# A change to a kernel

A Trainium2 kernel in raw Bass. Each change is traced through the code before it is run; then its result is given, and at the end why.

## The inputs

From the reference program:

~~~python
kernel_name = 'mk_adaln_ffn_d2_seqx_r8_699d55'
~~~

The reference program's inputs, by name, type and shape:

~~~text
x: float32 [128, 32, 512]
itok_B_8_3872: int32 [128]
itok_B_6_15: int32 [128]
L0_cond_log_dt: float32 [32]
L0_cond_C: float32 [32, 64, 2]
L0_cond_log_A_real: float32 [32, 64]
L0_cond_A_imag: float32 [32, 64]
L0_cond_D: float32 [32]
L0_ffn_W_base: float32 [512, 512]
L0_ffn_b_base: float32 [512]
L0_ffn_W_gate: float32 [8, 512]
L0_ffn_W_thr: float32 [512]
L0_ffn_b_thr: float32 [1]
L0_ffn_A_w: float32 [8, 16, 512]
L0_ffn_B_w: float32 [8, 512, 16]
L1_cond_base_weight: float32 [512, 512]
L1_cond_base_bias: float32 [512]
L1_cond_lora_A_w: float32 [32, 16, 512]
L1_cond_lora_B_w: float32 [32, 512, 16]
L1_ffn_gate_w: float32 [1792, 512]
L1_ffn_gate_su: float32 [1792, 4]
L1_ffn_gate_sv: float32 [4, 512]
L1_ffn_up_w: float32 [1792, 512]
L1_ffn_up_su: float32 [1792, 4]
L1_ffn_up_sv: float32 [4, 512]
L1_ffn_down_w: float32 [512, 1792]
L1_ffn_down_su: float32 [512, 4]
L1_ffn_down_sv: float32 [4, 1792]
~~~

## The kernel

This version passes the check below. Parts that the changes do not touch are left out, as marked.

~~~python
from contextlib import ExitStack
import math
import concourse.bass as bass
from concourse import mybir
F32 = mybir.dt.float32
F32R = mybir.dt.float32r
I32 = mybir.dt.int32
U32 = mybir.dt.uint32
ALU = mybir.AluOpType
ACT = mybir.ActivationFunctionType
AX = mybir.AxisListType
P = 128
BATCH, SEQ, DIM = 128, 32, 512
KD = DIM // P
# ... lines 15 to 17 left out
AGW = EXPERTS * RANK0 + EXPERTS + 2
ADAPTERS, RANK1 = 32, 16
# ... lines 20 to 25 stand in the diff
LA, LC = 16, 32
NPH = LA + LA + LC + 2
NDEC = LA + LC
HQ = 8
# ... lines 30 to 37 left out
H_BANK = ((3, 0), (1, 2))
Z_BANK = (((3, 1), (0, 2)), ((2, 2), (3, 2)))
def wait(eng, sem, value):
    if isinstance(value, int) and value <= 0:
        return
    eng.wait_ge(sem, value)
def build(nc, t):
    ctx = ExitStack()
    with ctx:
        def sem(name):
            return ctx.enter_context(nc.semaphore(name))
        def sb(name, shape, dt=F32, scope=ctx):
            return scope.enter_context(nc.sbuf_tensor(name, shape, dt))
        def ps(name, shape, scope):
            return scope.enter_context(nc.psum_tensor(name, shape, F32))
        gate_w = sb("gate_w", [P, KD, HID])
        up_w = sb("up_w", [P, KD, HID])
        down_w = sb("down_w", [P, CH, DIM])
        wstage = sb("wstage", [P, KD, DIM])
        ident = sb("ident", [P, P])
        sa = ExitStack()
        base_r = sb("base_r", [P, 2, KD, DIM], F32R, sa)
        ag_raw = sb("ag_raw", [P, KD, AGW], F32, sa)
        ag_r = sb("ag_r", [P, 2, KD, AGW], F32R, sa)
        moeb_raw = sb("moeb_raw", [P, DIM], F32, sa)
        moeb_r = sb("moeb_r", [P, 2, DIM], F32R, sa)
        mask = sb("mask", [P, DIM], F32, sa)
        bias0 = sb("bias0", [P, DIM], F32, sa)
        len_i = sb("len_i", [P, 1], I32, sa)
# ... lines 67 to 82 stand in the diff
        mult = sb("mult", [P, 3, NPH], F32, s4)
        e_in = sb("e_in", [P, 2, SEQ], F32, s4)
# ... lines 85 to 88 left out
        e_p = sb("e_p", [P, 2, SEQ], I32, s4)
# ... lines 90 to 97 left out
        decay = sb("decay", [P, SEQ, NDEC], F32, s4)
        zeros = sb("zeros", [SEQ, 2, P], F32, s4)
# ... lines 100 to 105 stand in the diff
        k_r = toep[0:LA, :, :, :].rearrange("a s t (h c) -> a s (t h) c", c=LC)
        xr = sb("xr", [P, 2, DIM], F32, sa)
        ym = sb("ym", [P, DIM], F32, sa)
# ... lines 109 to 122 stand in the diff
        sB = ExitStack()
        proj_r = sb("proj_r", [P, 2, KD, DIM], F32R, sB)
        bias1 = sb("bias1", [P, KD], F32, sB)
        blockmask = sb("blockmask", [P, UT], F32, sB)
        idx_i = sb("idx_i", [P, 2 * NG], I32, sB)
# ... lines 128 to 132 left out
        at_r = sb("at_r", [P, 2, KD, P], F32R, sB)
# ... lines 134 to 137 left out
        xt_r = [sb(f"xt_r{n}", [P, 2, KD, UT], F32R, sB) for n in range(2)]
        z_r = sb("z_r", [P, 2, KD, GT], F32R, sB)
        gate_r = [sb(f"gate_r{n}", [P, 2, KD, P], F32R, sB) for n in range(2)]
        up_r = [sb(f"up_r{n}", [P, 2, KD, P], F32R, sB) for n in range(2)]
# ... lines 142 to 147 left out
        acc = [ps(f"acc{n}", [P, DIM], pB) for n in range(GT // P)]
        bank = [ps(f"bank{n}", [P, GT], pB) for n in range(4)]
# ... lines 150 to 152 left out
        s_cst = sem("constants_in")
        s_w0 = sem("block0_weights_in")
# ... lines 155 to 170 stand in the diff
        s_red = sem("phases_reduced")
        s_sin = sem("sines")
        s_decp = sem("decay_exponents")
# ... lines 174 to 179 left out
        s_kz = sem("kernel_pad_zeroed")
# ... lines 181 to 183 left out
        s_mask = sem("mask_made")
        x_in = [sem(f"x_in{n}") for n in range(2)]
        toep_in = [sem(f"toeplitz_in{n}") for n in range(2)]
# ... lines 187 to 193 stand in the diff
        ym_done = sem("y_masked")
        ty_done = sem("y_transposed")
# ... lines 196 to 240 left out
        act_hi = sem("hidden_high")
        act_split = sem("hidden_split")
# ... lines 243 to 266 stand in the diff
                return h, h % 2, h // 2
            return 2 * i + off, off % 2, i + off // 2
        def exists(h):
# ... lines 270 to 281 stand in the diff
            return 2 * i + first, first % 2, i + first // 2
        block = ctx.enter_context(nc.Block())
        @block.sync
        def _(sp):
# ... lines 286 to 323 stand in the diff
            for part in range(2):
                dst = bass.AP(tensor=k_d.tensor, offset=part * KROW + P - 1,
# ... lines 326 to 330 left out
            def load_toep(i, off):
                h, slot, k = position(i, off)
                if exists(h):
                    wait(sp, conv_done, h - 1)
                    src = bass.AP(tensor=k_d.tensor, offset=h * (2 * KROW), ap=[[1, P], [KROW, 2], [1, DIM]])
                    sp.dma_start(toep[:, slot, :, :].bitcast(F32), src).then_inc(toep_in[slot], 16)
            def load_xr(i, off):
                h, slot, k = position(i, off)
                if exists(h):
                    wait(sp, x1_done, h - 1)
                    sp.dma_start(xr[:, slot, :], x_d[:, bass.ds(h, 1), :].rearrange("b a d -> b (a d)")
                                 ).then_inc(xr_in[slot], 16)
            def store_x1(i, off):
                h, slot, k = position(i, off)
                if exists(h):
# ... lines 346 to 352 stand in the diff
                load_xr(i, off + 1)
                store_x1(i, off - 1)
            phase_a(sp, turn)
# ... lines 356 to 361 left out
            def load_xt(g, u):
# ... lines 363 to 365 left out
                elif not isinstance(g, int) or g:
                    sp.wait_ge(full[1], 10 * g - 8)
                sp.dma_start(xt[:], x1_tok[bass.ds(s * UT, UT), :].rearrange("(t p) d -> p t d", p=P)
                             ).then_inc(xt_in, 16)
            def load_res(g):
                wait(sp, out_out, 16 * g)
                sp.dma_start(res[:], x1_tok[bass.ds(g * GT, GT), :].rearrange("(t p) d -> p t d", p=P)
                             ).then_inc(res_in, 16)
            def store_out(g):
                sp.wait_ge(out_made, g + 2)
                sp.dma_start(out_tok[bass.ds(g * GT, GT), :].rearrange("(t p) d -> p t d", p=P), res[:]
# ... lines 377 to 383 left out
            with sp.Fori(1, NG - 1) as g:
# ... lines 385 to 388 left out
            load_res(NG - 1)
            store_out(NG - 1)
# ... lines 391 to 399 stand in the diff
                return mult[:, row, n0:n1].unsqueeze(1).to_broadcast([P, hs, n1 - n0])
            for q in range(SEQ // HQ):
                hs = slice(q * HQ, (q + 1) * HQ)
                if q >= 2:
                    pool.wait_ge(s_red, q - 1)
                hi = theta_h[:, hs].bitcast(F32).unsqueeze(2).to_broadcast([P, HQ, NPH])
                lo = theta_l[:, hs].unsqueeze(2).to_broadcast([P, HQ, NPH])
                pool.tensor_tensor(ph_h[:, q % 2], hi, by_mult(0, 0, NPH, HQ), ALU.mult)
                pool.tensor_tensor(ph_l[:, q % 2], lo, by_mult(0, 0, NPH, HQ), ALU.mult).then_inc(s_prod, 1)
                pool.wait_ge(s_prod, 2 * q + 1)
                pool.tensor_tensor(ph_l[:, q % 2], ph_l[:, q % 2], by_mult(2, 0, NPH, HQ), ALU.add
                                   ).then_inc(s_prod, 1)
            pool.tensor_tensor(decay[:, :, 0:LA], rho[:].unsqueeze(2).to_broadcast([P, SEQ, LA]),
                               by_mult(0, 0, LA, SEQ), ALU.mult)
# ... lines 414 to 444 stand in the diff
            phase_a(pool, turn)
            pool.wait_ge(idx_ready, 1)
            for s in range(2 * NG):
                g, u = divmod(s, 2)
                row = bass.IndirectOffsetOnAxis(ap=idx_u[:, s:s + 1], axis=0)
# ... lines 450 to 452 left out
                wait(pool, bg_split, s)
                pool.indirect_dma_start(b_raw[:], None, t["lora_b"], row).then_inc(b_in, 16)
        @block.scalar
# ... lines 456 to 500 stand in the diff
                    act.wait_ge(thw_done, p + 1)
                    wait(act, moe_done, p - 1)
                    high(hwt_r[:, pslot, 0], ps_th[:, 0:P]).then_inc(hwt_hi, 1)
                if exists(h):
                    sm = small[:, slot]
                    act.wait_ge(sh_done, h + 1)
                    act.activation(sm[:, 16:24], sm[:, 8:16], ACT.Exp, accum_out=sm[:, 1:2])
                    act.activation(sm[:, 2:3], ps_s[:, EXPERTS * RANK0 + EXPERTS:EXPERTS * RANK0 + EXPERTS + 1],
                                   ACT.Exp, bias=nbthr[:, 1:2], scale=-1.0).then_inc(ex_done, 1)
                n, nslot, _ = position(i, off + 1)
                if exists(n):
                    act.wait_ge(ty_done, n + 1)
                    wait(act, base_done, n - 1)
                    high(yt_r[:, nslot, 0], ps_ty[:]).then_inc(yt_hi, 1)
                if not (isinstance(i, int) and 2 * i + off + 3 < 2):
                    u_high(i, off + 3)
            phase_a(act, turn)
# ... lines 518 to 520 left out
            high(proj_r[:, 0], wstage[:]).then_inc(proj_hi, 1)
            def split_gu(c):
                c, slot, _ = at_chunk(c)
                high(gate_r[slot][:, 0], gate_w[:, :, bass.ds(c * P, P)]).then_inc(gate_hi, 1)
                high(up_r[slot][:, 0], up_w[:, :, bass.ds(c * P, P)]).then_inc(up_hi, 1)
            def unit_in(g, u):
# ... lines 527 to 531 left out
                high(at_r[:, 0], bank[2][:].rearrange("p (k n) -> p k n", k=KD)).then_inc(at_hi, 1)
            def unit_b(g, u):
                act.wait_ge(b_in, 16 * (2 * g + u + 1))
                high(bg_r[:, 0], b_raw[:]).then_inc(bg_hi, 1)
            def unit_h(g, u):
                act.wait_ge(hm_made, 2 * g + u + 1)
                high(hm_r[:, 0], hm[:]).then_inc(hm_hi, 1)
            def unit_z(g, u, j):
                b, n = Z_BANK[u][j]
                act.wait_ge(full[b], 10 * g + n + 1)
                for o in range(2):
                    k = 2 * j + o
                    last = act.activation(z_r[:, 0, k, u * UT:(u + 1) * UT], bank[b][:, o * UT:(o + 1) * UT],
                                          ACT.Identity, bias=bias1[:, k:k + 1])
                last.then_inc(z_hi, 1)
            def chunk(g, c, nxt, mid=None):
# ... lines 548 to 558 left out
                high(act_r[slot][:, 0], act32[:]).then_inc(act_hi, 1)
                if nxt is not None:
                    split_gu(nxt)
            def group(g, last):
# ... lines 563 to 569 left out
                chunk(g, CH - 2, 0)
                chunk(g, CH - 1, 1, mid=lambda: unit_in(g + 1, 0))
# ... lines 572 to 587 left out
            with act.Fori(0, NG - 1) as g:
# ... lines 589 to 591 left out
        def _(dve):
            def low(out, whole, high_):
                return dve.tensor_tensor(out, whole, high_.bitcast(F32), ALU.subtract)
# ... lines 595 to 600 stand in the diff
                ins.then_inc(s_step, 1)
                dve.wait_ge(s_step, steps[0])
            def expm1(n, x):
                T, K, R, H, PW = (v[:, 0:n] for v in (e_t, e_k, e_r, e_h, e_p))
                step(dve.tensor_scalar(e_in[:, 0:n], x, -87.0, 88.0, ALU.max, ALU.min))
                x = e_in[:, 0:n]
                step(dve.tensor_scalar(T, x, LOG2E, MAGIC + 127.0, ALU.mult, ALU.add))
                step(dve.tensor_scalar(K, T, -(MAGIC + 127.0), None, ALU.add))
                step(dve.tensor_single_scalar(PW, T.bitcast(I32), 23, op=ALU.logical_shift_left))
# ... lines 610 to 622 left out
            dve.tensor_tensor(theta_l[:], theta[:], theta_h[:].bitcast(F32), ALU.subtract)
            step(dve.scalar_tensor_tensor(rho[:], ea, -1.0, dt, ALU.mult, ALU.mult))
            dve.sem_inc(s_th, 1)
            for q in range(SEQ // HQ):
                hs = slice(q * HQ, (q + 1) * HQ)
                T = ph_t[:, q % 2]
                if q >= 2:
                    dve.wait_ge(s_sin, q - 1)
                step(dve.tensor_tensor(T, theta[:, hs].unsqueeze(2).to_broadcast([P, HQ, NPH]),
                                       mult[:, 0, :].unsqueeze(1).to_broadcast([P, HQ, NPH]), ALU.mult))
                step(dve.scalar_tensor_tensor(T, T, 1.0 / (2 * math.pi),
                                              mult[:, 1, :].unsqueeze(1).to_broadcast([P, HQ, NPH]),
                                              ALU.mult, ALU.add))
                step(dve.tensor_scalar(T, T, MAGIC, None, ALU.add))
                step(dve.tensor_scalar(T, T, -MAGIC, None, ALU.add))
                dve.wait_ge(s_prod, 2 * (q + 1))
                H, L = ph_h[:, q % 2], ph_l[:, q % 2]
                step(dve.scalar_tensor_tensor(H, T, -TWO_PI_1, H, ALU.mult, ALU.add))
                step(dve.scalar_tensor_tensor(H, T, -TWO_PI_2, H, ALU.mult, ALU.add))
# ... lines 642 to 657 stand in the diff
            step(dve.scalar_tensor_tensor(em1[:], pw, -1.0, em1[:], ALU.add, ALU.add))
            dve.wait_ge(s_sin, SEQ // HQ)
# ... lines 660 to 669 left out
            step(dve.tensor_tensor(NR, NR, T0, ALU.subtract))
# ... lines 671 to 679 left out
            step(dve.tensor_tensor(T0, T0, T1, ALU.subtract))
# ... lines 681 to 687 left out
            step(dve.tensor_tensor(pfac[:], cs, AL.unsqueeze(2).to_broadcast([P, SEQ, LA]), ALU.mult))
            step(dve.tensor_tensor(pfac[:], pfac[:], sn, ALU.add))
# ... lines 690 to 700 stand in the diff
            low(ag_r[:, 1], ag_raw[:], ag_r[:, 0])
            low(moeb_r[:, 1], moeb_raw[:], moeb_r[:, 0]).then_inc(s_wsp, 1)
# ... lines 703 to 708 left out
            first = trig[0:1, :, 0:1].rearrange("a h c -> a (h c)")
            dve.tensor_tensor(first, first, dvec[0:1, :], ALU.add).then_inc(s_kc, 1)
            dve.wait_ge(s_kh, 1)
            low(k_r[:, 1], k_sb, k_r[:, 0]).then_inc(s_ks, 1)
            def u_low(i, off):
# ... lines 714 to 730 stand in the diff
                    dve.wait_ge(hwt_hi, p + 1)
                    low(hwt_r[:, pslot, 1], ps_th[:, 0:P], hwt_r[:, pslot, 0]).then_inc(hwt_done, 1)
                if exists(h):
# ... lines 734 to 742 left out
                    dve.tensor_scalar(sm[:, 8:16], ps_s[:, e0:e0 + EXPERTS], sm[:, 0:1], None, ALU.subtract
# ... lines 744 to 747 left out
                    gstep(dve.tensor_scalar(sm[:, 24:32], sm[:, 16:24], sm[:, 3:4], sm[:, 4:5],
                                            ALU.mult, ALU.subtract))
# ... lines 750 to 757 left out
                    dve.wait_ge(w_done, h + 1)
                    dve.tensor_tensor(hw[:].rearrange("p (e r) -> p e r", r=RANK0),
# ... lines 760 to 765 stand in the diff
                    wait(dve, x1_out[pslot], 16 * pk)
                    dve.tensor_tensor(x1t[:, pslot, :], ps_b[pslot][:], xr[:, pslot, :], ALU.add
                                      ).then_inc(x1_done, 1)
                n, nslot, _ = position(i, off + 1)
                if exists(n):
                    dve.wait_ge(yt_hi, n + 1)
# ... lines 772 to 777 stand in the diff
                    wait(dve, ty_done, v)
                    dve.tensor_tensor(ym[:], ps_y[:], mask[:], ALU.mult).then_inc(ym_done, 1)
            phase_a(dve, turn)
            dve.wait_ge(proj_hi, 1)
            low(proj_r[:, 1], wstage[:], proj_r[:, 0]).then_inc(proj_split, 1)
# ... lines 783 to 791 left out
            def split_gu(c, n):
                c, slot, _ = at_chunk(c)
                dve.wait_ge(gate_hi, n + 1)
                low(gate_r[slot][:, 1], gate_w[:, :, bass.ds(c * P, P)], gate_r[slot][:, 0]).then_inc(gate_split, 1)
                dve.wait_ge(up_hi, n + 1)
                low(up_r[slot][:, 1], up_w[:, :, bass.ds(c * P, P)], up_r[slot][:, 0]).then_inc(up_split, 1)
            def unit_in(g, u):
                s = 2 * g + u
                for j in range(2):
                    dve.wait_ge(xt_hi, 2 * s + j + 1)
                    low(xt_r[u][:, 1, 2 * j:2 * j + 2, :], bank[j][:].rearrange("p (k n) -> p k n", k=2),
                        xt_r[u][:, 0, 2 * j:2 * j + 2, :]).then_inc(xt_split, 1)
                dve.wait_ge(at_hi, s + 1)
                low(at_r[:, 1], bank[2][:].rearrange("p (k n) -> p k n", k=KD), at_r[:, 0]).then_inc(at_split, 1)
            def unit_b(g, u):
                s = 2 * g + u
                dve.wait_ge(bg_hi, s + 1)
                low(bg_r[:, 1], b_raw[:], bg_r[:, 0]).then_inc(bg_split, 1)
            def unit_h(g, u):
# ... lines 811 to 814 left out
                low(hm_r[:, 1], hm[:], hm_r[:, 0]).then_inc(hm_split, 1)
            def unit_z(g, u, j):
                b, n = Z_BANK[u][j]
                dve.wait_ge(z_hi, 4 * g + 2 * u + j + 1)
                for o in range(2):
                    k = 2 * j + o
                    last = dve.scalar_tensor_tensor(z_r[:, 1, k, u * UT:(u + 1) * UT],
# ... lines 822 to 824 left out
                last.then_inc(z_split, 1)
            def chunk(g, c, nxt, mid=None):
# ... lines 827 to 836 left out
                low(act_r[slot][:, 1], act32[:], act_r[slot][:, 0]).then_inc(act_split, 1)
# ... lines 838 to 841 left out
            def evacuate(g):
                dve.wait_ge(down_done, CH * (g + 1) + 2)
                dve.wait_ge(res_in, 16 * (g + 1))
                for n in range(GT // P):
                    last = dve.tensor_tensor(res[:, n, :], acc[n][:], res[:, n, :], ALU.add)
                last.then_inc(out_made, 1)
# ... lines 848 to 857 left out
            def group(g, last):
                with dve.Fori(0, CH // 2 - 1) as i:
                    chunk(g, pair(i, 0), pair(i, 2))
                    chunk(g, pair(i, 1), pair(i, 3))
                if last:
                    chunk(g, CH - 2, None)
                    chunk(g, CH - 1, None)
                    evacuate(g)
                    return
                chunk(g, CH - 2, 0)
                chunk(g, CH - 1, 1, mid=lambda: unit_in(g + 1, 0))
# ... lines 869 to 874 left out
            with dve.Fori(0, NG - 1) as g:
                group(g, False)
            group(NG - 1, True)
# ... lines 878 to 883 stand in the diff
                    for a, b in PASSES:
# ... lines 885 to 897 stand in the diff
                last = pe.matmul(ps_k[j][0:LA, hh * LC:(hh + 1) * LC], pfac[:, h, :], decay[:, h, LA:NDEC],
# ... lines 899 to 921 stand in the diff
                v, vslot, vk = position(i, off + 2)
                yt = [[yt_r[:, slot, part, j, :] for part in range(2)] for j in range(KD)]
                if exists(h):
                    pe.wait_ge(yt_done, h + 1)
# ... lines 926 to 934 stand in the diff
                    pe.wait_ge(hwt_done, p + 1)
                    split3(ps_b[pslot][:], [[hwt_r[:, pslot, part, :] for part in range(2)]],
                           [[moeb_r[:, part, :] for part in range(2)]], start=False).then_inc(moe_done, 1)
                if exists(n):
                    pe.wait_ge(ym_done, n + 1)
                    wait(pe, yt_done, n)
                    for j in range(KD):
                        last = pe.transpose(ps_ty[:, j, :], ym[:, j * P:(j + 1) * P], ident[:])
# ... lines 943 to 950 stand in the diff
                    wait(pe, ym_done, v)
                    for j in range(KD):
                        last = split3(ps_y[:, j * P:DIM], [[ut_r[:, vslot, part, j, :] for part in range(2)]],
                                      [[toep[:, vslot, part, 0:DIM - j * P] for part in range(2)]],
                                      start=j == 0, stop=j == KD - 1)
                    last.then_inc(conv_done, 1)
                if exists(h):
                    pe.wait_ge(hw_done, h + 1)
                    wait(pe, hwt_done, h)
                    pe.transpose(ps_th[:, 0:P], hw[:], ident[:]).then_inc(thw_done, 1)
            phase_a(pe, turn)
            def unit_in(g, u):
                s = 2 * g + u
                pe.wait_ge(xt_in, 16 * (s + 1))
                for j in range(2):
                    if u:
                        pe.wait_ge(xt_split, 4 * g + 1 + j)
                    elif j == 0:
                        wait(pe, silu_done, CH * g - 1)
                    else:
                        wait(pe, mul_done, CH * g)
                    for kk in range(2):
                        k = 2 * j + kk
                        for tt in range(2):
                            last = pe.transpose(bank[j][:, kk * UT + tt * P:kk * UT + (tt + 1) * P],
                                                xt[:, tt, k * P:(k + 1) * P], ident[:])
                    last.then_inc(full[j], 1)
# ... lines 978 to 980 left out
                else:
                    wait(pe, silu_done, CH * g)
                for k in range(KD):
                    last = pe.transpose(bank[2][:, k * P:(k + 1) * P], a_raw[:, k * P:(k + 1) * P], ident[:])
                last.then_inc(full[2], 1)
            def unit_h(g, u):
                b, _ = H_BANK[u]
                pe.wait_ge(xt_split, 4 * g + 2 * u + 2)
                pe.wait_ge(at_split, 2 * g + u + 1)
                if not u:
                    wait(pe, mul_done, CH * g + 1)
                split3(bank[b][:, 0:UT], [[at_r[:, part, k, :] for part in range(2)] for k in range(KD)],
                       [[xt_r[u][:, part, k, :] for part in range(2)] for k in range(KD)]).then_inc(full[b], 1)
            def unit_z(g, u, j):
                b, _ = Z_BANK[u][j]
# ... lines 996 to 1003 left out
                for o in range(2):
# ... lines 1005 to 1011 left out
                    last = split3(out, [[bg_r[:, part, c * P:(c + 1) * P] for part in range(2)]],
                                  [[hm_r[:, part, :] for part in range(2)]], start=False)
                last.then_inc(full[b], 1)
            def gate_up(g, c):
                cc, slot, _ = at_chunk(c)
                n = CH * g + cc
                z = [[z_r[:, part, k, :] for part in range(2)] for k in range(KD)]
                for w, split, b, before in ((gate_r, gate_split, 2 * slot, silu_done),
# ... lines 1020 to 1024 left out
                    else:
                        pe.wait_ge(before, n - 1 if before is silu_done else n)
                    last = split3(bank[b][:], [[w[slot][:, part, k, :] for part in range(2)] for k in range(KD)], z)
                    last.then_inc(full[b], 1)
            def down(g, c):
                cc, slot, _ = at_chunk(c)
# ... lines 1031 to 1035 left out
                for tt in range(GT // P):
                    last = split3(acc[tt][:], [[act_r[slot][:, part, tt * P:(tt + 1) * P] for part in range(2)]],
                                  [[down_r[slot][:, part, :] for part in range(2)]],
                                  start=isinstance(c, int) and c == 0, stop=isinstance(c, int) and c == CH - 1)
                last.then_inc(down_done, 1)
# ... lines 1041 to 1074 left out
def kernel(**inputs):
# ... lines 1076 to 1079 left out
    def con(v):
        return np.ascontiguousarray(v)
    def both(v):
        return np.concatenate([v.T, v.T], axis=0)
# ... lines 1084 to 1092 left out
        sign], axis=1)
# ... lines 1094 to 1100 left out
    rows = np.arange(P) // RANK1
    data = {
        "x": a["x"],
        "s4_pack": con(pack),
        "phase_table": table,
        "d_row": con(a["L0_cond_D"][None, :]),
        "ident": np.eye(P, dtype=f),
        "iota": np.arange(DIM, dtype=f),
        "lengths": con(a["itok_B_8_3872"][:, None]),
        "b_thr": a["L0_ffn_b_thr"],
        "b_base": a["L0_ffn_b_base"],
        "base_wt": con(a["L0_ffn_W_base"].T),
        "ag_wt": con(np.concatenate([a["L0_ffn_A_w"].reshape(EXPERTS * RANK0, DIM).T, a["L0_ffn_W_gate"].T,
                                     a["L0_ffn_W_thr"][:, None], np.zeros((DIM, 1), f)], axis=1)),
        "moe_bt": con(a["L0_ffn_B_w"].transpose(0, 2, 1).reshape(EXPERTS * RANK0, DIM)),
        "up_wt": con(a["L1_ffn_up_w"].T),
        "gate_wt": con(a["L1_ffn_gate_w"].T),
        "down_wt": con(a["L1_ffn_down_w"].T),
        "proj_wt": con(a["L1_cond_base_weight"].T),
        "bias1_cols": con(a["L1_cond_base_bias"].reshape(KD, P).T),
        "lora_a": con(a["L1_cond_lora_A_w"].reshape(ADAPTERS * RANK1, DIM)),
        "lora_b": con(a["L1_cond_lora_B_w"].transpose(0, 2, 1).reshape(ADAPTERS * RANK1, DIM)),
# ... lines 1123 to 1131 stand in the diff
    for name, v in data.items():
# ... lines 1133 to 1140 stand in the diff
    return r.results[0]["out_x"]
~~~

## The check

Each version is built for the chip and then run in the instruction-level simulator with its race detector on. The run must end, and the outputs must be finite and agree with the reference within bounds. A version can fail by a data race, a semaphore race, a deadlock, NaN or inf, wrong values, a read of memory that it has not written, or a refusal by the build. The simulator fills memory that was never written with NaN and refuses most reads of bytes that still belong to an earlier tile.

## Change 1, to the kernel above

~~~diff
--- before.py
+++ after.py
@@ -20,6 +20,10 @@
 HID = 1792
 CH = HID // P
 LR = 4
+GW = HID // KD
+SC_MOV = (0, HID, 2 * HID)
+SC_STAT = (2 * HID + DIM, 2 * HID + 2 * DIM, 2 * HID + 3 * DIM)
+SC_ALL = 3 * HID + 3 * DIM
 GT = 512
 NG = BATCH * SEQ // GT
 UT = 256
@@ -67,16 +71,16 @@
         len_f = sb("len_f", [P, 1], F32, sa)
         nbthr = sb("nbthr", [P, 2], F32, sa)
         xa = sb("xa", [P, 2, DIM], F32, sa)
-        um = sb("um", [P, 2, DIM], F32, sa)
+        um = sb("um", [P, 2, KD, P], F32, sa)
         ut_r = sb("ut_r", [P, 2, 2, KD, P], F32R, sa)
         small = sb("small", [P, 2, 64], F32, sa)
         hw = sb("hw", [P, P], F32, sa)
         hwt_r = sb("hwt_r", [P, 2, 2, P], F32R, sa)
-        thin_raw = [sb(f"thin_raw{m}", [P, DIM], F32, sa) for m in range(3)]
-        thin_r = [sb(f"thin_r{m}", [P, DIM], F32R, sa) for m in range(3)]
-        wide_raw = sb("wide_raw", [P, HID], F32, sa)
-        wide_r = [sb(f"wide_r{m}", [P, HID], F32R, sa) for m in range(2)]
-        scale_sb = sb("scale_sb", [P, 2, DIM], F32, sa)
+        scales_r = sb("scales_r", [P, SC_ALL], F32R, sa)
+        mask_t = sb("mask_t", [P, KD, P], F32, sa)
+        len_row = sb("len_row", [P, P], I32, sa)
+        len_rowf = sb("len_rowf", [P, P], F32, sa)
+        place = sb("place", [P, KD], F32, sa)
         dvec = sb("dvec", [P, SEQ], F32, sa)
         s4 = ExitStack()
         pack = sb("pack", [P, 6, SEQ], F32, s4)
@@ -100,6 +104,7 @@
         trig = sb("trig", [P, SEQ, NPH], F32, s4)
         ph_t, ph_h, ph_l = (gate_w[:, n, 0:2 * HQ * NPH].rearrange("p (s h n) -> p s h n", s=2, h=HQ)
                             for n in range(3))
+        scales_raw = down_w[:].rearrange("p c n -> p (c n)")[:, 0:SC_ALL]
         s4.close()
         toep = sb("toep", [P, 2, 2, DIM], F32R, sa)
         k_sb = trig[0:LA, :, 0:LC]
@@ -109,14 +114,12 @@
         yt_r = sb("yt_r", [P, 2, 2, KD, P], F32R, sa)
         x1t = sb("x1t", [P, 2, DIM], F32, sa)
         pa = ExitStack()
-        ps_tu = ps("ps_tu", [P, KD, P], pa)
         ps_y = ps("ps_y", [P, DIM], pa)
         ps_ty = ps("ps_ty", [P, KD, P], pa)
         ps_s = ps("ps_s", [P, DIM], pa)
         ps_th = ps("ps_th", [P, DIM], pa)
-        ps_w0 = ps("ps_w0", [P, DIM], pa)
+        ps_w = [ps(f"ps_w{n}", [P, DIM], pa) for n in range(2)]
         ps_b = [ps(f"ps_b{n}", [P, DIM], pa) for n in range(2)]
-        ps_w = [ps_w0, ps_b[1]]
         ps_k = [ps_y, ps_b[0]]
         pa.close()
         sa.close()
@@ -155,16 +158,12 @@
         s_w0b = sem("block0_small_weights_in")
         s_proj = sem("proj_weights_in")
         s_big = [sem(f"{n}_weights_in") for n in ("up", "down", "gate")]
-        s_thin = [sem(f"thin_scales{m}_in") for m in range(3)]
-        s_wide = [sem(f"wide_scales{m}_in") for m in range(3)]
+        s_scl = sem("scales_in")
         s_zero = sem("scales_zeroed")
         s_thi = sem("scales_high")
         s_tsp = sem("scales_split")
         s_wfull = sem("scale_tile_full")
-        s_wfree = sem("scale_tile_read")
-        s_wcopy = sem("scale_tile_copied")
         s_wmul = sem("scale_tile_applied")
-        s_gmul = sem("gate_tile_applied")
         s_step = sem("s4_vector_step")
         s_th = sem("theta_parts")
         s_prod = sem("phase_products")
@@ -187,7 +186,6 @@
         xr_in = [sem(f"x_residual_in{n}") for n in range(2)]
         x1_out = [sem(f"x1_out{n}") for n in range(2)]
         um_done = sem("x_masked")
-        tu_done = sem("u_transposed")
         ut_hi = sem("u_high")
         ut_done = sem("u_split")
         conv_done = sem("conv_done")
@@ -243,24 +241,18 @@
         down_done = sem("down_done")
         full = [sem(f"bank{n}_full") for n in range(4)]
         x_d, out_d = t["x"], t["out"]
+        x_t = t["x_t"]
         x1_d = nc.dram_tensor("x1_scratch", (BATCH, SEQ, DIM), F32, kind="Internal").ap()
         k_d = nc.dram_tensor("kernel_scratch", (SEQ, 2, KROW), F32, kind="Internal").ap()
         x1_tok = x1_d.rearrange("b h d -> (b h) d")
         out_tok = out_d.rearrange("b h d -> (b h) d")
-        GW = HID // KD
-        up_tiles = [(1, k, q) for q in range(KD) for k in range(KD)]
-        down_tiles = [(2, c, 0) for c in range(CH)]
-        gate_tiles = [(0, k, q) for q in range(KD) for k in range(KD)]
-        pool_tiles = up_tiles + down_tiles
-        wide_of = {1: 0, 2: 1, 0: 0}
-        order = {1: 0, 2: 1, 0: 2}
-        def tile_ops(tile):
-            m, a, q = tile
+        def tile_ops(m, a, q):
             if m == 2:
-                return wide_r[wide_of[m]][:, a * P:(a + 1) * P], thin_r[m][:, :], down_w[:, a, :], DIM
+                return (scales_r[:, SC_STAT[2] + a * P:SC_STAT[2] + (a + 1) * P],
+                        scales_r[:, SC_MOV[2]:SC_MOV[2] + DIM], down_w[:, a, :], DIM)
             w = gate_w if m == 0 else up_w
-            return (thin_r[m][:, a * P:(a + 1) * P], wide_r[wide_of[m]][:, q * GW:(q + 1) * GW],
-                    w[:, a, q * GW:(q + 1) * GW], GW)
+            return (scales_r[:, SC_STAT[m] + a * P:SC_STAT[m] + (a + 1) * P],
+                    scales_r[:, bass.ds(q * GW + SC_MOV[m], GW)], w[:, a, bass.ds(q * GW, GW)], GW)
         def position(i, off):
             if isinstance(i, int):
                 h = 2 * i + off
@@ -270,12 +262,14 @@
             return not isinstance(h, int) or 0 <= h < SEQ
         def phase_a(eng, turn):
             for h in range(-5, 2):
-                turn(0, h)
-            with eng.Fori(1, SEQ // 2 - 3) as i:
-                turn(i, 0)
-                turn(i, 1)
-            for h in range(SEQ - 6, SEQ + 1):
-                turn(0, h)
+                turn(0, h, [])
+            for m, first, end in ((1, 1, 5), (0, 5, 9), (None, 9, SEQ // 2 - 3)):
+                with eng.Fori(first, end) as i:
+                    for off in range(2):
+                        turn(i, off, [] if m is None else
+                             [(4 * (i - 1) + 2 * off + j, m, 2 * off + j, i - first) for j in range(2)])
+            for n, h in enumerate(range(SEQ - 6, SEQ + 1)):
+                turn(0, h, [(2 * KD * KD + 2 * n + j, 2, 2 * n + j, 0) for j in range(2)])
         def at_chunk(c):
             return (c, c % 2, c // 2) if isinstance(c, int) else c
         def pair(i, first):
@@ -286,38 +280,27 @@
             sp.dma_start(pack[:], t["s4_pack"]).then_inc(s_par, 16)
             sp.dma_start(mult[:], t["phase_table"]).then_inc(s_par, 16)
             sp.dma_start(dvec[0:1, :], t["d_row"]).then_inc(s_par, 16)
+            sp.dma_start(len_row[:], t["lengths_row"].partition_broadcast(P)).then_inc(s_cst, 16)
+            sp.dma_start(place[:], t["place"]).then_inc(s_cst, 16)
             sp.dma_start(ident[:], t["ident"]).then_inc(s_cst, 16)
             sp.dma_start(mask[:], t["iota"].partition_broadcast(P)).then_inc(s_cst, 16)
             sp.dma_start(len_i[:], t["lengths"]).then_inc(s_cst, 16)
             sp.dma_start(nbthr[:, 0:1], t["b_thr"].partition_broadcast(P)).then_inc(s_cst, 16)
-            sp.dma_start(bias0[:], t["b_base"].partition_broadcast(P)).then_inc(s_cst, 16)
-            sp.wait_ge(s_zero, 1)
-            def scales(m):
-                thin, wide = (t["scale_thin"], t["scale_wide"])
-                for q in range(4):
-                    sp.dma_start(thin_raw[m][32 * q:32 * q + LR, :], thin[m]).then_inc(s_thin[m], 16)
-                if order[m]:
-                    sp.wait_ge(s_tsp, order[m])
-                for q in range(4):
-                    sp.dma_start(wide_raw[32 * q:32 * q + LR, :], wide[m]).then_inc(s_wide[m], 16)
-            scales(1)
-            sp.dma_start(up_w[:], t["up_wt"].rearrange("(k p) i -> p k i", p=P)).then_inc(s_big[0], 16)
             def load_x(i, off):
                 h, slot, k = position(i, off)
                 if exists(h):
                     wait(sp, um_done, h - 1)
-                    sp.dma_start(xa[:, slot, :], x_d[:, bass.ds(h, 1), :].rearrange("b a d -> b (a d)")
+                    sp.dma_start(xa[:, slot, :], x_t[bass.ds(h, 1)].rearrange("a p n -> p (a n)")
                                  ).then_inc(x_in[slot], 16)
             sp.dma_start(wstage[:], t["base_wt"].rearrange("(k p) n -> p k n", p=P)).then_inc(s_w0, 16)
             sp.dma_start(ag_raw[:], t["ag_wt"].rearrange("(k p) n -> p k n", p=P)).then_inc(s_w0b, 16)
             sp.dma_start(moeb_raw[:], t["moe_bt"]).then_inc(s_w0b, 16)
-            sp.dma_start(down_w[:], t["down_wt"].rearrange("(c p) n -> p c n", p=P)).then_inc(s_big[1], 16)
             load_x(0, 0)
             load_x(0, 1)
-            scales(2)
-            sp.wait_ge(s_sin, SEQ // HQ)
-            sp.dma_start(gate_w[:], t["gate_wt"].rearrange("(k p) i -> p k i", p=P)).then_inc(s_big[2], 16)
-            scales(0)
+            sp.wait_ge(s_zero, 2)
+            for q in range(4):
+                sp.dma_start(scales_raw[32 * q:32 * q + LR, :], t["scales"]).then_inc(s_scl, 16)
+            sp.dma_start(bias0[:], t["b_base"].partition_broadcast(P)).then_inc(s_cst, 16)
             sp.wait_ge(s_kz, 1)
             sp.dma_start(k_d[:, :, 0:P - 1], zeros[:, :, 0:P - 1]).then_inc(s_kout, 16)
             sp.wait_ge(s_ks, 1)
@@ -346,7 +329,7 @@
                     sp.wait_ge(x1_done, h + 1)
                     sp.dma_start(x1_d[:, bass.ds(h, 1), :].rearrange("b a d -> b (a d)"), x1t[:, slot, :]
                                  ).then_inc(x1_out[slot], 16)
-            def turn(i, off):
+            def turn(i, off, _):
                 load_toep(i, off + 3)
                 if not (isinstance(i, int) and 2 * i + off + 5 < 2):
                     load_x(i, off + 5)
@@ -391,9 +374,7 @@
             sp.wait_ge(out_out, 16 * NG)
         @block.gpsimd
         def _(pool):
-            for m in range(3):
-                pool.memset(thin_raw[m][:], 0.0)
-            pool.memset(wide_raw[:], 0.0).then_inc(s_zero, 1)
+            pool.memset(scales_raw[:, 0:SC_STAT[0]], 0.0).then_inc(s_zero, 1)
             pool.wait_ge(s_par, 48)
             pool.wait_ge(s_th, 1)
             def by_mult(row, n0, n1, hs):
@@ -414,31 +395,33 @@
             pool.tensor_tensor(decay[:, :, LA:NDEC], rho[:].unsqueeze(2).to_broadcast([P, SEQ, LC]),
                                by_mult(0, 2 * LA, 2 * LA + LC, SEQ), ALU.mult).then_inc(s_decp, 1)
             pool.memset(zeros[:], 0.0).then_inc(s_kz, 1)
-            pool.wait_ge(s_cst, 80)
-            pool.wait_ge(s_mask, 2)
+            pool.wait_ge(s_thi, 3)
+            pool.wait_ge(s_decp, 1)
+            pool.wait_ge(s_kz, 1)
+            for n, (n0, n1, p0, p1) in enumerate(((SC_MOV[0], SC_STAT[0], 32, 64),
+                                                  (SC_MOV[0], SC_STAT[0], 96, 128),
+                                                  (SC_STAT[0], SC_ALL, 64, 128))):
+                wait(pool, s_tsp, n)
+                pool.tensor_tensor(scales_r[p0:p1, n0:n1], scales_raw[p0:p1, n0:n1],
+                                   scales_r[p0:p1, n0:n1].bitcast(F32), ALU.subtract).then_inc(s_tsp, 1)
+            pool.wait_ge(s_tsp, 3)
+            pool.wait_ge(s_mask, 1)
             def mask_x(i, off):
                 h, slot, k = position(i, off)
                 if exists(h):
-                    wait(pool, tu_done, h - 1)
+                    wait(pool, ut_done, h - 1)
                     pool.wait_ge(x_in[slot], 16 * (k + 1))
-                    back = bass.AP(tensor=um[:].tensor, offset=slot * DIM + P - 1,
-                                   ap=[[2 * DIM, P], [P, KD], [-1, P]])
-                    pool.tensor_tensor(back, xa[:, slot, :].rearrange("p (j m) -> p j m", m=P),
-                                       mask[:].rearrange("p (j m) -> p j m", m=P), ALU.mult).then_inc(um_done, 1)
+                    pool.tensor_tensor(um[:, slot], xa[:, slot].rearrange("p (j b) -> p j b", b=P), mask_t[:],
+                                       ALU.mult).then_inc(um_done, 1)
             mask_x(0, 0)
             mask_x(0, 1)
-            for n, tile in enumerate(pool_tiles):
-                _, _, w, width = tile_ops(tile)
-                pool.wait_ge(s_wcopy, n + 1)
-                if tile[1:] == (0, 0):
-                    pool.wait_ge(s_big[order[tile[0]]], 16)
-                pool.tensor_tensor(w, w, scale_sb[:, n % 2, 0:width], ALU.mult).then_inc(s_wmul, 1)
+            pool.wait_ge(s_cst, 16 * 7)
             def add_bias(i, off):
                 h, slot, k = position(i, off)
                 if exists(h):
                     pool.wait_ge(xr_in[slot], 16 * (k + 1))
                     pool.tensor_tensor(xr[:, slot, :], xr[:, slot, :], bias0[:], ALU.add).then_inc(xb_done, 1)
-            def turn(i, off):
+            def turn(i, off, _):
                 if not (isinstance(i, int) and 2 * i + off + 4 < 2):
                     mask_x(i, off + 4)
                 add_bias(i, off)
@@ -456,45 +439,38 @@
         def _(act):
             def high(out, in_):
                 return act.activation(out, in_, ACT.Copy)
-            def high_scales(m):
-                act.wait_ge(s_thin[m], 64)
-                act.wait_ge(s_wide[m], 64)
-                high(thin_r[m][:], thin_raw[m][:])
-                high(wide_r[wide_of[m]][:], wide_raw[:]).then_inc(s_thi, 1)
-            high_scales(1)
+            act.dma_start(up_w[:], t["up_wt"].rearrange("(k p) i -> p k i", p=P)).then_inc(s_big[1], 16)
+            def high_scales(n):
+                act.wait_ge(s_scl, 64)
+                n0, n1 = (0, *SC_MOV[1:], SC_ALL)[n:n + 2]
+                high(scales_r[:, n0:n1], scales_raw[:, n0:n1]).then_inc(s_thi, 1)
             for q in range(SEQ // HQ):
                 act.wait_ge(s_red, q + 1)
                 act.activation(trig[:, q * HQ:(q + 1) * HQ, :], ph_t[:, q % 2], ACT.Sin).then_inc(s_sin, 1)
+                if q < 3:
+                    high_scales(q)
+            act.wait_ge(s_sin, SEQ // HQ)
+            act.dma_start(gate_w[:], t["gate_wt"].rearrange("(k p) i -> p k i", p=P)).then_inc(s_big[0], 16)
             act.wait_ge(s_decp, 1)
             act.activation(decay[:], decay[:], ACT.Exp).then_inc(s_dec, 1)
-            high_scales(2)
             act.wait_ge(s_w0, 16)
             high(base_r[:, 0], wstage[:]).then_inc(s_whi, 1)
             act.wait_ge(s_w0b, 32)
             high(ag_r[:, 0], ag_raw[:])
             high(moeb_r[:, 0], moeb_raw[:]).then_inc(s_whi, 1)
-            def copy_scales(n):
-                _, _, _, width = tile_ops(pool_tiles[n])
-                act.wait_ge(s_wfull, n + 1)
-                wait(act, s_wmul, n - 1)
-                act.activation(scale_sb[:, n % 2, 0:width], ps_w[n % 2][:, 0:width], ACT.Copy
-                               ).then_inc(s_wcopy, 1)
-            KAT = len(pool_tiles)
-            for n in range(KAT):
-                copy_scales(n)
             act.wait_ge(s_kc, 3)
             high(k_r[:, 0], k_sb).then_inc(s_kh, 1)
             def u_high(i, off):
                 h, slot, k = position(i, off)
                 if exists(h):
-                    act.wait_ge(tu_done, h + 1)
+                    act.wait_ge(um_done, h + 1)
                     wait(act, conv_done, h - 1)
-                    high(ut_r[:, slot, 0], ps_tu[:]).then_inc(ut_hi, 1)
+                    high(ut_r[:, slot, 0], um[:, slot]).then_inc(ut_hi, 1)
             u_high(0, 0)
-            act.wait_ge(s_wfull, len(up_tiles))
-            high_scales(0)
             u_high(0, 1)
-            def turn(i, off):
+            act.wait_ge(s_tsp, 3)
+            act.dma_start(down_w[:], t["down_wt"].rearrange("(c p) n -> p c n", p=P)).then_inc(s_big[2], 16)
+            def turn(i, off, _):
                 h, slot, _ = position(i, off)
                 p, pslot, _ = position(i, off - 1)
                 if exists(p):
@@ -595,6 +571,7 @@
             dve.sem_inc(mul_done, 1)
             dve.sem_inc(act_split, 1)
             dve.sem_inc(out_made, 1)
+            dve.memset(scales_raw[:, SC_STAT[0]:SC_ALL], 0.0).then_inc(s_zero, 1)
             steps = [0]
             def step(ins):
                 steps[0] += 1
@@ -642,16 +619,6 @@
                 step(dve.tensor_tensor(H, H, L, ALU.add))
                 step(dve.scalar_tensor_tensor(H, T, -TWO_PI_3, H, ALU.mult, ALU.add))
                 dve.tensor_scalar(T, H, -PI_IN, PI_IN, ALU.max, ALU.min).then_inc(s_red, 1)
-            def low_scales(m, n):
-                dve.wait_ge(s_thi, n + 1)
-                thin = (thin_r[m], thin_raw[m])
-                wide = (wide_r[wide_of[m]], wide_raw)
-                stat, mov = (wide, thin) if m == 2 else (thin, wide)
-                dve.tensor_tensor(stat[0][64:128], stat[1][64:128], stat[0][64:128].bitcast(F32), ALU.subtract)
-                dve.tensor_tensor(mov[0][32:64], mov[1][32:64], mov[0][32:64].bitcast(F32), ALU.subtract)
-                dve.tensor_tensor(mov[0][96:128], mov[1][96:128], mov[0][96:128].bitcast(F32), ALU.subtract
-                                  ).then_inc(s_tsp, 1)
-            low_scales(1, 0)
             expm1(1, rho[:].unsqueeze(1))
             pw = e_p[:, 0, :].bitcast(F32)
             step(dve.tensor_tensor(em1[:], pw, e_h[:, 0, :], ALU.mult))
@@ -690,11 +657,14 @@
             dve.wait_ge(s_dec, 1)
             dve.tensor_tensor(pfac[:], pfac[:], decay[:, :, 0:LA], ALU.mult)
             dve.tensor_tensor(decay[:, :, LA:NDEC], decay[:, :, LA:NDEC], qs, ALU.mult).then_inc(s_fac, 1)
-            dve.wait_ge(s_cst, 80)
+            dve.wait_ge(s_cst, 16 * 7)
+            dve.tensor_copy(len_rowf[:], len_row[:])
             step(dve.tensor_copy(len_f[:], len_i[:]))
+            for j in range(KD):
+                last = dve.tensor_scalar(mask_t[:, j, :], len_rowf[:], place[:, j:j + 1], None, ALU.is_gt)
+            last.then_inc(s_mask, 1)
             dve.tensor_scalar(mask[:], mask[:], len_f[:, 0:1], None, ALU.is_lt).then_inc(s_mask, 1)
             dve.tensor_scalar(nbthr[:, 1:2], nbthr[:, 0:1], -1.0, None, ALU.mult).then_inc(s_mask, 1)
-            low_scales(2, 1)
             dve.wait_ge(s_whi, 1)
             low(base_r[:, 1], wstage[:], base_r[:, 0]).then_inc(s_wsp, 1)
             dve.wait_ge(s_whi, 2)
@@ -714,17 +684,17 @@
                 h, slot, k = position(i, off)
                 if exists(h):
                     dve.wait_ge(ut_hi, h + 1)
-                    low(ut_r[:, slot, 1], ps_tu[:], ut_r[:, slot, 0]).then_inc(ut_done, 1)
+                    low(ut_r[:, slot, 1], um[:, slot], ut_r[:, slot, 0]).then_inc(ut_done, 1)
             u_low(0, 0)
-            low_scales(0, 2)
             u_low(0, 1)
-            dve.wait_ge(s_big[2], 16)
-            for n, tile in enumerate(gate_tiles):
-                _, _, w, width = tile_ops(tile)
-                dve.wait_ge(s_wfull, len(pool_tiles) + n + 1)
-                dve.tensor_tensor(w, w, ps_w[n % 2][:, 0:width], ALU.mult).then_inc(s_gmul, 1)
+            def apply_scales(tile):
+                n, m, a, q = tile
+                _, _, w, width = tile_ops(m, a, q)
+                dve.wait_ge(s_big[m], 16)
+                dve.wait_ge(s_wfull, n + 1)
+                dve.tensor_tensor(w, w, ps_w[a % 2][:, 0:width], ALU.mult).then_inc(s_wmul, 1)
             GS = 8
-            def turn(i, off):
+            def turn(i, off, tiles):
                 h, slot, k = position(i, off)
                 p, pslot, pk = position(i, off - 1)
                 if exists(p):
@@ -760,6 +730,8 @@
                                       ps_s[:, 0:e0].rearrange("p (e r) -> p e r", r=RANK0),
                                       sm[:, 32:40].unsqueeze(2).to_broadcast([P, EXPERTS, RANK0]), ALU.mult
                                       ).then_inc(hw_done, 1)
+                if tiles:
+                    apply_scales(tiles[0])
                 if exists(p):
                     dve.wait_ge(moe_done, p + 1)
                     dve.wait_ge(xb_done, p + 1)
@@ -772,6 +744,8 @@
                     low(yt_r[:, nslot, 1], ps_ty[:], yt_r[:, nslot, 0]).then_inc(yt_done, 1)
                 if not (isinstance(i, int) and 2 * i + off + 3 < 2):
                     u_low(i, off + 3)
+                if tiles:
+                    apply_scales(tiles[1])
                 v, vslot, _ = position(i, off + 2)
                 if exists(v):
                     dve.wait_ge(conv_done, v + 1)
@@ -878,6 +852,7 @@
         @block.tensor
         def _(pe):
             pe.sem_inc(down_done, 2)
+            pe.sem_inc(s_wmul, 2)
             def split3(out, w, x, start=True, stop=True):
                 n, total = 0, len(w) * len(PASSES)
                 for wk, xk in zip(w, x):
@@ -885,13 +860,6 @@
                         last = pe.matmul(out, wk[a], xk[b], start=start and n == 0, stop=stop and n == total - 1)
                         n += 1
                 return last
-            def scale_tile(n, tile, ready):
-                lhs, rhs, _, width = tile_ops(tile)
-                pe.wait_ge(s_tsp, ready)
-                pe.matmul(ps_w[n % 2][:, 0:width], lhs, rhs, start=True, stop=True).then_inc(s_wfull, 1)
-            for n, tile in enumerate(pool_tiles):
-                wait(pe, s_wcopy, n - 1)
-                scale_tile(n, tile, order[tile[0]] + 1)
             pe.wait_ge(s_fac, 1)
             for h in range(SEQ):
                 j, hh = divmod(h, SEQ // 2)
@@ -899,23 +867,15 @@
                                  start=True, stop=True)
                 if hh == SEQ // 2 - 1:
                     last.then_inc(s_k, 1)
-            def turn_u(i, off):
-                h, slot, k = position(i, off)
-                if exists(h):
-                    pe.wait_ge(um_done, h + 1)
-                    wait(pe, ut_done, h)
-                    for j in range(KD):
-                        last = pe.transpose(ps_tu[:, j, :], um[:, slot, j * P:(j + 1) * P], ident[:])
-                    last.then_inc(tu_done, 1)
-            pe.wait_ge(s_cst, 80)
-            turn_u(0, 0)
-            turn_u(0, 1)
-            pe.wait_ge(s_wcopy, len(pool_tiles))
-            for n, tile in enumerate(gate_tiles):
-                wait(pe, s_gmul, n - 1)
-                scale_tile(n, tile, 3)
+            def scale_tile(tile):
+                n, m, a, q = tile
+                lhs, rhs, _, width = tile_ops(m, a, q)
+                pe.wait_ge(s_wmul, n + 1)
+                pe.matmul(ps_w[a % 2][:, 0:width], lhs, rhs, start=True, stop=True).then_inc(s_wfull, 1)
+            pe.wait_ge(s_cst, 16 * 7)
             pe.wait_ge(s_wsp, 2)
-            def turn(i, off):
+            pe.wait_ge(s_tsp, 3)
+            def turn(i, off, tiles):
                 h, slot, k = position(i, off)
                 p, pslot, _ = position(i, off - 1)
                 n, nslot, _ = position(i, off + 1)
@@ -926,9 +886,10 @@
                     wait(pe, hw_done, h)
                     split3(ps_s[:, 0:AGW], yt, [[ag_r[:, part, j, :] for part in range(2)] for j in range(KD)]
                            ).then_inc(ag_done, 1)
+                for tile in tiles:
+                    scale_tile(tile)
+                if exists(h):
                     wait(pe, x1_done, h - 1)
-                    if isinstance(h, int) and h < 2:
-                        pe.wait_ge(s_gmul, len(gate_tiles))
                     base = [[base_r[:, part, j, :] for part in range(2)] for j in range(KD)]
                     split3(ps_b[slot][:], yt[0:2], base[0:2], stop=False)
                 if exists(p):
@@ -943,8 +904,6 @@
                     last.then_inc(ty_done, 1)
                 if exists(h):
                     split3(ps_b[slot][:], yt[2:4], base[2:4], start=False, stop=False).then_inc(base_done, 1)
-                if not (isinstance(i, int) and 2 * i + off + 3 < 2):
-                    turn_u(i, off + 3)
                 if exists(v):
                     pe.wait_ge(ut_done, v + 1)
                     pe.wait_ge(toep_in[vslot], 16 * (vk + 1))
@@ -1123,9 +1082,13 @@
         "blockmask": con((np.arange(UT)[None, :] // SEQ == rows[:, None]).astype(f)),
         "adapter_rows": con(np.repeat(a["itok_B_6_15"].reshape(2 * NG, P // RANK1), RANK1, axis=1).T),
         "rank_rows": (np.arange(P) % RANK1).astype(f)[:, None],
-        "scale_thin0": a["L1_ffn_gate_sv"], "scale_wide0": con(a["L1_ffn_gate_su"].T),
-        "scale_thin1": a["L1_ffn_up_sv"], "scale_wide1": con(a["L1_ffn_up_su"].T),
-        "scale_thin2": con(a["L1_ffn_down_su"].T), "scale_wide2": a["L1_ffn_down_sv"],
+        "scales": con(np.concatenate([
+            a["L1_ffn_gate_su"].T, a["L1_ffn_up_su"].T, a["L1_ffn_down_su"].T,
+            a["L1_ffn_gate_sv"], a["L1_ffn_up_sv"], a["L1_ffn_down_sv"]], axis=1)),
+        "x_t": con(a["x"].transpose(1, 2, 0).reshape(SEQ, KD, P, BATCH)[:, :, ::-1, :].transpose(0, 2, 1, 3)
+                   ).reshape(SEQ, P, KD * BATCH),
+        "lengths_row": con(a["itok_B_8_3872"]),
+        "place": con((np.arange(KD)[None, :] * P + (P - 1 - np.arange(P))[:, None]).astype(f)),
     }
     nc = bacc.Bacc("TRN2", target_bir_lowering=False, num_devices=1)
     t, arrays = {}, {}
@@ -1133,8 +1096,6 @@
         v = np.ascontiguousarray(v)
         arrays[f"in_{name}"] = v
         t[name] = nc.dram_tensor(f"in_{name}", v.shape, mybir.dt.from_np(v.dtype), kind="ExternalInput").ap()
-    t["scale_thin"] = [t[f"scale_thin{m}"] for m in range(3)]
-    t["scale_wide"] = [t[f"scale_wide{m}"] for m in range(3)]
     t["out"] = nc.dram_tensor("out_x", (BATCH, SEQ, DIM), F32, kind="ExternalOutput").ap()
     build(nc, t)
     r = run_bass_kernel_spmd(nc, [arrays], core_ids=[0])
~~~

### Trace

1. The diff in order.
 - Constants GW, SC_MOV=(0,1792,3584), SC_STAT=(4096,4608,5120), SC_ALL=6912.
 - SBUF: thin, wide and scale_sb buffers go; scales_r, mask_t, len_row, len_rowf and place come; um becomes [P,2,KD,P].
 - scales_raw is a view of down_w.
 - PSUM: ps_tu goes, ps_w becomes two banks of its own.
 - Semaphores: s_scl comes; s_thin, s_wide, s_wfree, s_wcopy, s_gmul and tu_done go; s_wmul changes owner.
 - phase_a passes tiles and splits its loop in three.
 - SP: new small loads, x_t, one scale load in four copies.
 - Pool: memset, low parts of the scales, mask in transposed layout.
 - ACT: issues the three weight DMAs, makes high parts.
 - DVE: second memset, mask_t, applies scales in turns.
 - PE: scale matmuls in turns, no u transpose.
 - Host: packed scales, x_t, lengths_row, place.

2. Space. Removed bytes per partition: 6144+6144+7168+14336+4096=37888. Added: 27648+2048+512+512+16=30736. SBUF shrinks. PSUM phase A holds y, ty, s, th, w0, w1, b0, b1, which is eight banks. scales_raw uses 6912 of the 14*512=7168 columns.

3. Scale layout. The host joins gate_su.T, up_su.T, down_su.T (1792+1792+512=4096 columns), then gate_sv, up_sv (512 each) and down_sv (1792). The offsets match. The old split made stationary rows 64..127 low and moving rows 32..63 and 96..127 low. Pool's three ranges do this for columns 0:4096 and 4096:6912. ACT's ranges are (0,1792), (1792,3584), (3584,6912), so every column gets a high part.

4. Is every byte of scales_raw written first? Pool zeros 0:4096, DVE zeros 4096:6912, both add 1 to s_zero, and SP waits for 2 before the four copies. `act.wait_ge(s_scl, 64)` needs all four. Pool waits `s_thi, 3`; ACT waits `s_tsp, 3` before the DMA into down_w. The raw scales are then dead, since Pool followed ACT's reads.

5. Can the startup form a cycle? ACT needs s_red(1..4), whose DVE code needs s_prod from Pool, produced before Pool's s_thi wait. high_scales needs s_scl from SP, which needs only the memsets and its own small loads. DVE needs s_dec, which follows ACT's sines. s_mask comes from DVE after s_cst 112; the increments are len_row, place, ident, mask, len_i, nbthr and bias0, seven times 16. bias0 is issued before SP waits on s_kz. No cycle closes.

6. Mask values. x_t[h,p,j,b] is x[b,h,128j+127-p]. The old reversal plus transpose gave the same. place is 128j+127-p, and `is_gt` gives length > position, equal to the old `is_lt`. len_rowf is written just before `step(...)`, and the wait on the later in-order DVE instruction stands between it and the mask_t reads. ScalarE, VectorE and GpSimd queues are strict FIFO as the Trainium skill's PSUM page says; the explicit step wait supplies the visibility that the DRAIN does not.

7. um reuse. mask_x(h) waits ut_done h-1, so item h-2 has been read by DVE, which itself followed ut_hi; both readers are covered. Pool turn 10 masks item 14 and needs u_low(12), done in DVE turn 9. ACT's u_high(12) there needs conv_done 11, from PE turn 8. No cycle.

8. Tile numbering. i=1..4 give n=0..15 for up, i=5..8 give 16..31 for gate with q=i-5=0..3, and h=26..32 give n=32..45 for down chunks 0..13. 4*(i-1)+2*off+j has the parity of a, so ps_w[a%2] alternates. s_wmul starts at 2; tile 2 waits for 3, which is tile 0 applied. Tile 45 waits for 46, which is tile 43 applied, on the same bank. PE's initial increment precedes s_wfull, on which DVE's increments depend, so the mixture is ordered.

9. Turn order with tiles. In turn 10, PE's second tile needs DVE's second tile of turn 9. That follows yt_done for item 10, which PE already awaits, and u_low(12), closed in step 7. DVE's first tile needs s_wfull, issued by PE before its base matmul and needing nothing later of DVE.

10. Removed PE waits. ps_k[1] is ps_b[0]; base(0) used to wait s_gmul. Now conv(0) waits toep_in, which comes after s_ks, hence after ps_k was read out into k_sb. Base follows conv through yt_done. This closes.

11. Gate DMA into gate_w: ACT waits s_sin 4, so the ph_* views are dead. Up_w was formerly loaded after Pool's early memsets only, so it had no old contents to preserve.

12. The phase handoff. Phase B maps acc0..3 to y, ty, s, th and bank0..3 to w0, w1, b0, b1. In turn 32 DVE applies tile 44 (w0), adds x1 with x1_done, then applies tile 45 from w1, which is bank[1]. Does PE's first `transpose(bank[1]...)` follow that read? unit_in(0,0) waits xt_in; `wait(pe, mul_done, 0)` is skipped. xt_in follows x1_done 32 through the store and the load, but not tile 45. Two DMA round trips, each of about 2 µs, lie between; tile 45 is one 512-column DVE operation whose matmul is already issued. PE's opening phase-B lines (1041 to 1074), with any proj_split wait, are left out; such a wait would order tile 45. This remains open on the printed lines.

13. Other handoff memory. PE's last scales_r read precedes moe_done 32, hence x1_done, hence SP's loads into the sB area. down_w chunk 13 is read only much later, after further DVE events. Gate_w and up_w were finished many turns before.

14. Legality. Pool touches SBUF only, its slices start at partitions 32, 96 and 64, moving widths are 448 or 512, and each product fits one bank. `place[:, j:j+1]` is a legal per-partition scalar.

15. Layout, counts and order hold throughout. The riskiest new access is DVE's read of ps_w[1] for tile 45 against phase B's bank[1]; no printed line fully closes it, only the long DMA path after x1_done and a possible unseen wait. With no certain fault, a pass is forecast, with a data race on that bank as the rival.

Verdict before the run: it passes the check (chance of passing: 62 in 100).

### Result

The version passed the check.

## Why change 1 passed

A near version failed with a data race:

~~~text
RaceCondition: Serialization hazard (Pool instruction with Q7 core 2 reading SBUF partitions 32-47 then Pool instruction with Q7 core 0 reading SBUF partitions 32-47): the earlier instruction is Pool instruction #20 and engine Pool is only synchronized with Pool instructions through #17 when the current instruction issues; two Q7 cores both reading, or both writing, the same 16 SBUF partitions at the same time can corrupt data and hang the Pool engine (seen on trn2 hardware). Make the Pool engine wait for the earlier instruction's completion before it issues the current one.
Earlier instruction:
[cut]
~~~

From that version to this one:

~~~diff
--- before.py
+++ after.py
@@ -397,8 +397,13 @@
             pool.memset(zeros[:], 0.0).then_inc(s_kz, 1)
             pool.wait_ge(s_thi, 3)
-            for n0, n1, p0, p1 in ((SC_MOV[0], SC_STAT[0], 32, 64), (SC_MOV[0], SC_STAT[0], 96, 128),
-                                   (SC_STAT[0], SC_ALL, 64, 128)):
+            pool.wait_ge(s_decp, 1)
+            pool.wait_ge(s_kz, 1)
+            for n, (n0, n1, p0, p1) in enumerate(((SC_MOV[0], SC_STAT[0], 32, 64),
+                                                  (SC_MOV[0], SC_STAT[0], 96, 128),
+                                                  (SC_STAT[0], SC_ALL, 64, 128))):
+                wait(pool, s_tsp, n)
                 pool.tensor_tensor(scales_r[p0:p1, n0:n1], scales_raw[p0:p1, n0:n1],
                                    scales_r[p0:p1, n0:n1].bitcast(F32), ALU.subtract).then_inc(s_tsp, 1)
+            pool.wait_ge(s_tsp, 3)
             pool.wait_ge(s_mask, 1)
             def mask_x(i, off):
~~~

The easiest place to break is Pool's three low-part subtractions, which sit on partitions 32 to 63, 96 to 127 and 64 to 127. In a Pool compute instruction the Q7 cores are counted from the operand's start partition. So for partitions 32-47 core 0 serves the operand that starts at 32, while core 2 serves them in any Pool instruction that starts at 0.

The near version's message names exactly that pair: core 2 reading 32-47, then core 0 reading 32-47, with Pool synchronized only through #17 when the later instruction issues. The earlier one, #20, is likely the second `decay` product, which starts at partition 0.

`pool.wait_ge(s_decp, 1)` now waits for that product and `pool.wait_ge(s_kz, 1)` for the memset of `zeros`. `wait(pool, s_tsp, n)` separates the three subtractions from each other, and `pool.wait_ge(s_tsp, 3)` separates the last from `mask_x`, which starts at 0 again. The rule comes from the message and the stated core counting. The skill's GPSIMD page adds that consecutive Pool instructions are no barrier between cores.

On a chip. No chip run of this version is shown, and a pass in the simulator leaves that open.

The trace in hindsight. The forecast was right, but the trace never tested the place where the near version broke. Step 3 checked only the column and row ranges of Pool's subtractions, and step 14 closed their start partitions 32, 96 and 64 as legal. Neither mentions Q7 cores or the waits on `s_decp`, `s_kz` and `s_tsp` between Pool instructions.

Step 11 holds in substance. The old load of `up_w` waited only for `sp.wait_ge(s_zero, 1)`, which follows Pool's early memsets. The copies of `scales(1)` were issued between that wait and the load without a further wait, since `order[1]` is 0.

Step 12's doubt about tile 45 in `ps_w[1]` against `bank[1]` rested on left-out lines and a timing guess. The pass shows no race reported there in the simulator; which line orders it is not printed.

To carry over. When work on Pool moves to operands that start at a partition other than 0, check each earlier Pool instruction, not only the one just before, that has a different start partition and also reads, or also writes, the same 16 SBUF partitions: a wait or an explicit drain must cover its completion, even where both only read or touch unrelated tensors.
